# A change to a kernel

A Trainium2 kernel in Tile for eight cores. Each change is traced through the code before it is run; then its result is given, and at the end why.

## The inputs

From the reference program:

~~~python
kernel_name = 'mk_vit_tower_postln_d1_tok_img1024_r4_32d1c8'
~~~

The reference program's inputs, by name, type and shape, before any split over the cores:

~~~text
x: bfloat16 [16, 3, 96, 96]
L0_tok_ln1_w: bfloat16 [768]
L0_tok_W: bfloat16 [256, 768]
L0_tok_ln2_w: bfloat16 [256]
L0_attn_Wq: bfloat16 [2048, 256]
L0_attn_Wk: bfloat16 [2048, 256]
L0_attn_Wv: bfloat16 [2048, 256]
L0_attn_Wo: bfloat16 [256, 2048]
L0_attn_lambda_q1: bfloat16 [8, 128]
L0_attn_lambda_k1: bfloat16 [8, 128]
L0_attn_lambda_q2: bfloat16 [8, 128]
L0_attn_lambda_k2: bfloat16 [8, 128]
L0_attn_rms_scale: bfloat16 [256]
L0_ffn_Wg: bfloat16 [256, 8]
L0_ffn_W1: bfloat16 [8, 256, 352]
L0_ffn_W2: bfloat16 [8, 256, 352]
L0_ffn_W3: bfloat16 [8, 352, 256]
L0_ffn_Ws1: bfloat16 [256, 704]
L0_ffn_Ws2: bfloat16 [256, 704]
L0_ffn_Ws3: bfloat16 [704, 256]
~~~

## The kernel

This version passes the check below.

~~~python
import math
import ml_dtypes
import numpy as np
import concourse.tile as tile
from concourse import mybir
BF = mybir.dt.bfloat16
F32 = mybir.dt.float32
FH = mybir.dt.float16
ACT = mybir.ActivationFunctionType
ALU = mybir.AluOpType
AX = mybir.AxisListType
CORES = ("core_a", "core_b", "hbm")
G8 = [list(range(8))]
EPS = 1e-5
T = 72
LAMBDA_INIT = 0.8 - 0.6 * math.exp(-0.3)
SCALING = 1.0 / math.sqrt(128.0)
def input_shard_spec():
    return {
        "x": (CORES, None, None, None),
        "L0_tok_W": (CORES, None),
        "L0_attn_Wq": (CORES, None),
        "L0_attn_Wk": (CORES, None),
        "L0_attn_Wv": (CORES, None),
        "L0_attn_Wo": (None, CORES),
        "L0_attn_lambda_q1": (CORES, None),
        "L0_attn_lambda_k1": (CORES, None),
        "L0_attn_lambda_q2": (CORES, None),
        "L0_attn_lambda_k2": (CORES, None),
    }
def _posemb():
    dim = 256
    y, x = np.meshgrid(np.arange(6, dtype=np.float32), np.arange(6, dtype=np.float32), indexing="ij")
    omega = np.arange(dim // 4, dtype=np.float32) / np.float32(dim // 4 - 1)
    omega = (1.0 / np.float32(10000.0) ** omega).astype(np.float32)
    y = y.reshape(-1)[:, None] * omega[None, :]
    x = x.reshape(-1)[:, None] * omega[None, :]
    pe = np.concatenate([np.sin(x), np.cos(x), np.sin(y), np.cos(y)], axis=1).astype(np.float32)
    return np.concatenate([pe, pe], axis=0)
def _perm():
    m = np.zeros((128, 272), np.float32)
    m[:, 0:128] = np.eye(128)
    for b in range(2):
        for c in range(3):
            for i in range(6):
                for h in range(2):
                    m[((b * 3 + c) * 6 + i) * 2 + h, 128 + ((c * 2 + h) * 2 + b) * 6 + i] = 1.0
    for i in range(2):
        for q in range(36):
            m[64 * i + q, 200 + 36 * i + q] = 1.0
    return m.astype(ml_dtypes.bfloat16)
def kernel(tc: tile.TileContext, ins: dict, outs: list) -> None:
    nc = tc.nc
    out = outs[0]
    PE, V, S, P, SY = nc.tensor, nc.vector, nc.scalar, nc.gpsimd, nc.sync
    pe_d = nc.inline_tensor(_posemb(), name="posemb_tab")
    id_d = nc.inline_tensor(_perm(), name="ident_tab")
    ALLE = {mybir.EngineType.PE, mybir.EngineType.Activation, mybir.EngineType.DVE, mybir.EngineType.SP}
    with (
        tc.sbuf_pool(name="sb", bufs=1) as sb,
        tc.psum_pool(name="ps", bufs=5) as pp,
        tc.psum_pool(name="long", bufs=2) as lpool,
        tc.psum_pool(name="warm", bufs=1) as wp,
        tc.manual_schedule(engines=ALLE),
    ):
        def st(shape, dt, name):
            return sb.tile(shape, dt, name=name)
        def ps(shape, dt, name):
            return pp.tile(shape, dt, name=name, tag="bank")
        def psl(shape, dt, name):
            return lpool.tile(shape, dt, name=name, tag="lbank")
        xs = st([72, 8, 96], BF, "xs")
        SY.dma_start(out=xs[:], in_=ins["x"][:].flatten().rearrange("(q p w) -> q p w", q=72, p=8))
        idp = st([128, 272], BF, "idp")
        S.dma_start(out=idp[:], in_=id_d[:])
        idb = idp[:, 0:128]
        wn = st([32, 768], BF, "wn")
        SY.dma_start(out=wn[:], in_=ins["L0_tok_W"][:, :])
        vecs = st([6, 128], BF, "vecs")
        S.dma_start(out=vecs[:], in_=ins["L0_tok_ln1_w"].rearrange("(a b) -> a b", b=128))
        wqn = st([128, 2, 256], BF, "wqn")
        wkn = st([128, 2, 256], BF, "wkn")
        wvn = st([128, 2, 256], BF, "wvn")
        won = st([128, 2, 256], BF, "won")
        for w, k in ((wqn, "q"), (wkn, "k"), (wvn, "v"), (won, "o")):
            SY.dma_start(out=w[:], in_=ins["L0_attn_W" + k].rearrange("(c p) d -> p c d", p=128))
        vec2 = st([6, 128], BF, "vec2")
        P.dma_start(out=vec2[0:2, :], in_=ins["L0_attn_rms_scale"].rearrange("(a b) -> a b", b=128))
        g2 = st([T, 256], BF, "g2")
        pe = st([T, 256], F32, "pe")
        SY.dma_start(out=g2[:], in_=ins["L0_tok_ln2_w"][:].partition_broadcast(T))
        SY.dma_start(out=pe[:], in_=pe_d[:])
        for i, k in enumerate(("q1", "k1", "q2", "k2")):
            SY.dma_start(out=vec2[2 + i : 3 + i, :], in_=ins["L0_attn_lambda_" + k][:, :])
        wg = st([128, 2, 8], BF, "wg")
        SY.dma_start(out=wg[:], in_=ins["L0_ffn_Wg"].rearrange("(c p) d -> p c d", p=128))
        ws1 = st([128, 2, 704], BF, "ws1")
        ws2 = st([128, 2, 704], BF, "ws2")
        ws3 = st([128, 6, 256], BF, "ws3")
        w1 = st([128, 2, 8, 352], BF, "w1")
        w2 = st([128, 2, 8, 352], BF, "w2")
        w3 = st([128, 8, 3, 256], BF, "w3")
        def gate_loads(tile_ap):
            V.memset(tile_ap, 0.0)
        def load_shared():
            SY.dma_start(out=ws1[:], in_=ins["L0_ffn_Ws1"].rearrange("(c p) d -> p c d", p=128))
            SY.dma_start(out=ws2[:], in_=ins["L0_ffn_Ws2"].rearrange("(c p) d -> p c d", p=128))
        def load_up(w, key, e0, ne):
            for c in range(2):
                src = ins[key][e0 : e0 + ne, 128 * c : 128 * c + 128, :].rearrange("e p h -> p e h")
                SY.dma_start(out=w[:, c, e0 : e0 + ne, :], in_=src)
        def load_down(e0, ne):
            for k in range(2):
                src = ins["L0_ffn_W3"][e0 : e0 + ne, 128 * k : 128 * k + 128, :].rearrange("e p d -> p e d")
                SY.dma_start(out=w3[:, e0 : e0 + ne, k, :], in_=src)
            src = ins["L0_ffn_W3"][e0 : e0 + ne, 256:352, :].rearrange("e p d -> p e d")
            SY.dma_start(out=w3[0:96, e0 : e0 + ne, 2, :], in_=src)
        def load_shared_down():
            SY.dma_start(out=ws3[:, 0:5, :], in_=ins["L0_ffn_Ws3"][0:640, :].rearrange("(c p) d -> p c d", p=128))
            SY.dma_start(out=ws3[0:64, 5, :], in_=ins["L0_ffn_Ws3"][640:704, :])
        load_shared()
        junk = st([128, 512], BF, "junk")
        V.memset(junk[:], 1.0)
        ones = junk[:, 0:128]
        on32 = st([128, 128], F32, "on32")
        P.memset(on32[:], 1.0)
        S.preload_act_table_set("natural_log_exp_and_others")
        avg = st([128, 128], BF, "avg")
        V.memset(avg[:], 1.0 / 256)
        epc = st([128, 1], F32, "epc")
        V.memset(epc[:], EPS)
        ablk = [st([128, 8, T], FH, f"ablk{s}") for s in range(2)]
        P.memset(ablk[0][:], 0.0)
        V.memset(ablk[1][:], 0.0)
        wps = wp.tile([128, 512], F32, name="wps")
        def warm(n, cols=512):
            for _ in range(n):
                PE.matmul(wps[:, 0:cols], ones, junk[:, 0:cols], start=True, stop=True)
        warm(4)
        xr = st([72, 6, 8, 16], BF, "xr")
        V.tensor_copy(xr[:], xs[:].rearrange("q p (j w) -> q j p w", j=6))
        gv_ps = ps([128, 6], BF, "gv_ps")
        wt_ps = ps([128, 6, 32], BF, "wt_ps")
        for dc in range(6):
            PE.transpose(wt_ps[:, dc, :], wn[:, 128 * dc : 128 * dc + 128], idb[0:32, 0:32])
        PE.transpose(gv_ps[:], vecs[:], idb[0:6, 0:6])
        gv = st([128, 6], F32, "gv")
        V.tensor_scalar_mul(gv[:], gv_ps[:], -1.0)
        wm = st([128, 6, 32], FH, "wm")
        V.tensor_tensor(wm[:], wt_ps[:], gv[:].unsqueeze(2).to_broadcast([128, 6, 32]), ALU.mult)
        wa = st([128, 8, 6, 32], FH, "wa")
        with tc.collective(replica_groups=G8, shared_outs=[wa[:]], sems=1) as cc:
            inc = cc.remote_dma_broadcast_einops(wa[:], wm[:], remote_sem=cc.sems[0], repeat="R p c f -> S p R c f")
            cc.wait_inc(cc.sems[0], inc, acquire=[wa[:]])
        xt_ps = ps([128, 6, 12, 6], F32, "xt_ps")
        for j in range(6):
            PE.matmul(xt_ps[:, :, :, j], xr[:, j].rearrange("q p w -> q (p w)"), idp[0:72, 128:200], start=True, stop=True)
        xt = st([128, 6, T], BF, "xt")
        S.copy(xt[:], xt_ps[:].rearrange("p a b j -> p a (b j)"))
        warm(1)
        def wtrans_pe(src, nm):
            t_ps = ps([128, 2, 256], BF, nm + "_ps")
            for c in range(2):
                for ec in range(2):
                    PE.transpose(t_ps[:, c, 128 * ec : 128 * ec + 128], src[:, ec, 128 * c : 128 * c + 128], idb)
            return t_ps
        tq = wtrans_pe(wqn, "wqT")
        mu_ps = ps([128, T], F32, "mu_ps")
        for dc in range(6):
            PE.matmul(mu_ps[:], avg[:], xt[:, dc, :], start=dc == 0, stop=dc == 5)
        xc = st([128, 6, T], FH, "xc")
        xq = st([128, 6, T], BF, "xq")
        V.scalar_tensor_tensor(xc[:], mu_ps[:].unsqueeze(1).to_broadcast([128, 6, T]), 1.0 / 3, xt[:], ALU.mult, ALU.subtract)
        wqT = st([128, 2, 256], FH, "wqT")
        wkT = st([128, 2, 256], FH, "wkT")
        wvT = st([128, 2, 256], FH, "wvT")
        woT = st([128, 2, 256], FH, "woT")
        tk = wtrans_pe(wkn, "wkT")
        tv = wtrans_pe(wvn, "wvT")
        S.copy(wqT[:], tq[:])
        S.activation(xq[:], xc[:], ACT.Square)
        S.copy(wkT[:], tk[:])
        S.copy(wvT[:], tv[:])
        idh = st([128, 128], FH, "idh")
        V.tensor_copy(idh[:], idb)
        warm(3)
        z_ps = psl([T, 256], F32, "z_ps")
        for dc in range(6):
            PE.matmul(z_ps[:], xc[:, dc, :], wa[:, :, dc, :], start=dc == 0, stop=dc == 5)
        q_ps = psl([T, 1], F32, "q_ps")
        for dc in range(6):
            PE.matmul(q_ps[:], xq[:, dc, :], ones[:, 0:1], start=dc == 0, stop=dc == 5)
        epx = st([T, 1], F32, "epx")
        to = wtrans_pe(won, "woT")
        gw_ps = ps([128, 6], BF, "gw_ps")
        PE.transpose(gw_ps[:], vec2[:], idb[0:6, 0:6])
        rsc = st([128, 2], F32, "rsc")
        def ln_stats(src, eps_ap, nm):
            stt = st([T, 6], F32, nm + "_st")
            V.bn_stats(stt[:], src)
            if nm == "l2":
                V.tensor_scalar(epx[:], q_ps[:], EPS / 768, EPS * EPS, ALU.mult, ALU.add)
            mv = st([T, 2], F32, nm + "_mv")
            V.bn_aggr(mv[:], stt[:])
            lnv = st([T, 1], F32, nm + "_ln")
            S.activation(lnv[:], mv[:, 1:2], ACT.Ln, bias=eps_ap)
            r = st([T, 1], F32, nm + "_r")
            S.activation(r[:], lnv[:], ACT.Exp, scale=-0.5)
            return mv, r
        mv, r = ln_stats(z_ps[:], epx[:], "l2")
        zt = st([T, 256], F32, "zt")
        V.scalar_tensor_tensor(zt[:], z_ps[:], mv[:, 0:1], g2[:], ALU.subtract, ALU.mult)
        hb = st([T, 256], FH, "hb")
        V.scalar_tensor_tensor(hb[:], zt[:], r[:], pe[:], ALU.mult, ALU.add)
        lv = st([128, 6], F32, "lv")
        V.tensor_copy(lv[:], gw_ps[:])
        lp = st([128, 2], F32, "lp")
        V.tensor_tensor(lp[:], lv[:, 2::2], lv[:, 3::2], ALU.mult)
        V.tensor_scalar_mul(rsc[:], lv[:, 0:2], 1.0 - LAMBDA_INIT)
        warm(6)
        def gather_T(src, nm):
            t_ps = ps([128, 2, T], FH, nm + "_ps")
            for c in range(2):
                PE.transpose(t_ps[:, c, :], src[:, 128 * c : 128 * c + 128], idh[0:T, 0:T])
            mine = st([128, 2, T], FH, nm + "_mine")
            V.tensor_copy(mine[:], t_ps[:])
            al = st([128, 8, 2, T], FH, nm + "_all")
            with tc.collective(replica_groups=G8, shared_outs=[al[:]], sems=1) as cc:
                inc = cc.remote_dma_broadcast_einops(al[:], mine[:], remote_sem=cc.sems[0], repeat="R p c f -> S p R c f")
                cc.wait_inc(cc.sems[0], inc, acquire=[al[:]])
            return mine, al
        _, ha = gather_T(hb, "h")
        gate_loads(w1[0:1, 0, 0, 0:1])
        load_up(w1, "L0_ffn_W1", 0, 4)
        load_up(w1, "L0_ffn_W1", 4, 4)
        load_up(w2, "L0_ffn_W2", 0, 4)
        load_up(w2, "L0_ffn_W2", 4, 4)
        ls_ps = ps([128, 2], F32, "ls_ps")
        PE.matmul(ls_ps[:], on32[:], lp[:], start=True, stop=True)
        le = st([128, 2], F32, "le")
        for c in range(2):
            S.mul(woT[:, c, :], to[:, c, :], rsc[:, c : c + 1])
        S.activation(le[:], ls_ps[:], ACT.Exp)
        warm(3)
        m_ps = ps([128, 2, 256], F32, "m_ps")
        for c in range(2):
            for ec in range(2):
                PE.matmul(m_ps[:, c, :], wvn[:, ec, 128 * c : 128 * c + 128], woT[:, ec, :], start=ec == 0, stop=ec == 1)
        mm_ = st([128, 2, 256], FH, "mm")
        S.copy(mm_[:], m_ps[:])
        s_ps = [psl([128, 8, 36], F32, f"s{s}_ps") for s in range(2)]
        V.memset(s_ps[0][:], 0.0)
        V.memset(s_ps[1][:], 0.0)
        warm(2)
        nl = st([128, 1], F32, "nl")
        V.scalar_tensor_tensor(nl[:], le[:, 1:2], -LAMBDA_INIT, le[:, 0:1], ALU.add, ALU.subtract)
        den = st([128, 1], F32, "den")
        V.scalar_tensor_tensor(den[:], nl[:], -1.0, nl[:], ALU.mult, ALU.max)
        V.tensor_scalar(den[:], den[:], 1.0, None, ALU.add)
        il = st([128, 1], F32, "il")
        V.reciprocal(il[:], den[:])
        sel = [st([128, T], FH, f"sel{s}") for s in range(2)]
        V.tensor_scalar(sel[0][:], idp[:, 200:272], il[:], None, ALU.mult)
        V.tensor_scalar(sel[1][:], idp[:, 200:272], il[:], nl[:], ALU.mult, ALU.mult)
        leps = st([128, 1], F32, "leps")
        V.tensor_scalar(leps[:], il[:], il[:], EPS, ALU.mult, ALU.mult)
        qk = {n: st([128, 8, T], FH, n) for n in ("q0", "k0", "q1", "k1")}
        vT = st([128, 2, 8, T], FH, "vT")
        vw = st([T, 8, 256], FH, "vw")
        gm = st([T, 8, T], FH, "gm")
        def proj(n, hf, eng):
            sl = slice(4 * hf, 4 * hf + 4)
            w = {"q": wqT, "k": wkT, "v": wvT}[n[0]]
            sx = int(n[1])
            a_ps = ps([128, 4, T], F32, f"{n}_ps")
            for c in range(2):
                PE.matmul(a_ps[:], w[:, c, 128 * sx : 128 * sx + 128], ha[:, sl, c, :], start=c == 0, stop=c == 1)
            dst = vT[:, sx, sl, :] if n[0] == "v" else qk[n][:, sl, :]
            if eng is S:
                S.copy(dst, a_ps[:])
            else:
                eng.tensor_copy(dst, a_ps[:])
        def vw_bank(b):
            v_ps = ps([T, 2, 256], F32, "v_ps")
            for k in range(2):
                for c in range(2):
                    PE.matmul(v_ps[:, k, :], ha[:, 2 * b + k, c, :], mm_[:, c, :], start=c == 0, stop=c == 1)
            return v_ps
        def vw_evac(b, v_ps):
            S.copy(vw[:, 2 * b : 2 * b + 2, :], v_ps[:])
        def gram(hf, eng):
            g_ps = ps([T, 4, T], F32, "g_ps")
            for k in range(4):
                for ec in range(2):
                    PE.matmul(g_ps[:, k, :], vT[:, ec, 4 * hf + k, :], vT[:, ec, 4 * hf + k, :], start=ec == 0, stop=ec == 1)
            if eng is S:
                S.mul(gm[:, 4 * hf : 4 * hf + 4, :], g_ps[:], 1.0 / 256)
            else:
                eng.tensor_scalar_mul(gm[:, 4 * hf : 4 * hf + 4, :], g_ps[:], 1.0 / 256)
        mx = st([128, 2, 8], F32, "mx")
        dd = st([128, 2, 8, 36], F32, "dd")
        prob = st([128, 2, 8, 36], FH, "prob")
        sm = st([128, 2, 8], F32, "sm")
        rr = st([128, 2, 8], F32, "rr")
        A, B, AB = slice(0, 4), slice(4, 8), slice(0, 8)
        def scores(s):
            q, k = qk[f"q{s}"], qk[f"k{s}"]
            for R in range(8):
                for i in range(2):
                    PE.matmul(s_ps[s][64 * i : 64 * i + 36, R, :], q[:, R, 36 * i : 36 * i + 36], k[:, R, 36 * i : 36 * i + 36], start=True, stop=True)
        def smax(s, sl):
            V.reduce_max(mx[:, s, sl], s_ps[s][:, sl], axis=AX.X)
        def ssub(s, sl):
            n = sl.stop - sl.start
            V.tensor_tensor(dd[:, s, sl], s_ps[s][:, sl], mx[:, s, sl].unsqueeze(2).to_broadcast([128, n, 36]), ALU.subtract)
        def ex(s, sl):
            S.activation(prob[:, s, sl], dd[:, s, sl], ACT.Exp, scale=SCALING)
        def ssum(s, sl):
            V.reduce_sum(sm[:, s, sl], prob[:, s, sl], axis=AX.X)
        def norm(s, sl, eng):
            n = sl.stop - sl.start
            for i in range(2):
                eng.tensor_tensor(
                    ablk[s][64 * i : 64 * i + 36, sl, 36 * i : 36 * i + 36],
                    prob[64 * i : 64 * i + 36, s, sl],
                    rr[64 * i : 64 * i + 36, s, sl].unsqueeze(2).to_broadcast([36, n, 36]),
                    ALU.mult,
                )
        proj("q0", 0, S)
        proj("k0", 0, V)
        proj("q0", 1, S)
        proj("k0", 1, V)
        proj("q1", 0, S)
        proj("k1", 0, V)
        scores(0)
        smax(0, AB)
        proj("q1", 1, S)
        proj("k1", 1, S)
        ssub(0, AB)
        ex(0, AB)
        proj("v0", 0, S)
        scores(1)
        proj("v1", 0, S)
        smax(1, A)
        smax(1, B)
        ssub(1, A)
        ssub(1, B)
        ssum(0, AB)
        V.reciprocal(rr[:, 0], sm[:, 0])
        norm(0, AB, P)
        proj("v0", 1, S)
        ex(1, A)
        ex(1, B)
        proj("v1", 1, S)
        gram(0, S)
        gram(1, S)
        ssum(1, A)
        ssum(1, B)
        V.reciprocal(rr[:, 1], sm[:, 1])
        norm(1, A, V)
        norm(1, B, V)
        v_ps = [vw_bank(b) for b in range(4)]
        for b in range(4):
            vw_evac(b, v_ps[b])
        at = st([T, 8, T], FH, "at")
        at_ps = [ps([T, 4, T], F32, f"at_ps{hf}") for hf in range(2)]
        ga_ps = [psl([T, 4, T], F32, f"ga_ps{hf}") for hf in range(2)]
        pr = st([T, 8, T], FH, "pr")
        y_ps = [None] * 4
        def at_mm(hf):
            for k in range(4):
                for s in range(2):
                    PE.matmul(at_ps[hf][:, k, :], ablk[s][:, 4 * hf + k, :], sel[s][:], start=s == 0, stop=s == 1)
        def ga_mm(hf):
            for k in range(4):
                R = 4 * hf + k
                PE.matmul(ga_ps[hf][:, k, :], gm[:, R, :], at[:, R, :], start=True, stop=True)
        def y_bank(b):
            y_ps[b] = ps([T, 2, 256], F32, "y_ps")
            for k in range(2):
                PE.matmul(y_ps[b][:, k, :], at[:, 2 * b + k, :], vw[:, 2 * b + k, :], start=True, stop=True)
        at_mm(0)
        V.tensor_copy(at[:, A], at_ps[0][:])
        at_mm(1)
        ga_mm(0)
        S.copy(at[:, B], at_ps[1][:])
        V.tensor_tensor(pr[:, A], at[:, A], ga_ps[0][:], ALU.mult)
        y_bank(0)
        ga_mm(1)
        V.tensor_tensor(pr[:, B], at[:, B], ga_ps[1][:], ALU.mult)
        y_bank(1)
        y_bank(2)
        ss_ps = ps([T, 8], F32, "ss_ps")
        for R in range(8):
            PE.matmul(ss_ps[:, R : R + 1], pr[:, R, :], ones[0:T, 0:1], start=True, stop=True)
        y_bank(3)
        ssc = st([T, 8], F32, "ssc")
        V.tensor_scalar(ssc[:], ss_ps[:], 0.0, None, ALU.max)
        lnr = st([T, 8], F32, "lnr")
        S.activation(lnr[:], ssc[:], ACT.Ln, bias=leps[0:T])
        ri = st([T, 8], F32, "ri")
        S.activation(ri[:], lnr[:], ACT.Exp, scale=-0.5)
        ysend = st([T, 8, 256], FH, "ysend")
        V.tensor_tensor(ysend[:, 0:2, :], y_ps[0][:], ri[:, 0:2].unsqueeze(2).to_broadcast([T, 2, 256]), ALU.mult)
        for k in range(2):
            S.mul(ysend[:, 2 + k, :], y_ps[1][:, k, :], ri[:, 2 + k : 3 + k])
        V.tensor_tensor(ysend[:, 4:6, :], y_ps[2][:], ri[:, 4:6].unsqueeze(2).to_broadcast([T, 2, 256]), ALU.mult)
        S.mul(ysend[:, 6, :], y_ps[3][:, 0, :], ri[:, 6:7])
        V.tensor_scalar(ysend[:, 7, :], y_ps[3][:, 1, :], ri[:, 7:8], None, ALU.mult)
        gate_loads(w3[0:1, 0, 0, 0:1])
        gate_loads(ws3[0:1, 0, 0:1])
        load_shared_down()
        load_down(0, 8)
        yr = st([T, 8, 256], FH, "yr")
        with tc.collective(replica_groups=G8, shared_outs=[yr[:]], sems=1) as cc:
            inc = cc.remote_dma_broadcast_einops(yr[:], ysend[:], remote_sem=cc.sems[0], rearrange="R p S f -> S p R f")
            cc.wait_inc(cc.sems[0], inc, acquire=[yr[:]])
        a_ps = ps([T, 256], F32, "acc_ps")
        PE.matmul(a_ps[:], idh[0:T, 0:T], hb[:], start=True, stop=False)
        warm(7)
        for R in range(8):
            PE.matmul(a_ps[:], idh[0:T, 0:T], yr[:, R, :], start=False, stop=R == 7)
        mv2, r2 = ln_stats(a_ps[:], epc[0:T], "lm")
        S.preload_act_table_set("silu_and_others")
        h2b = st([T, 256], FH, "h2b")
        V.tensor_scalar(h2b[:], a_ps[:], mv2[:, 0:1], r2[:], ALU.subtract, ALU.mult)
        warm(7)
        ht_ps = ps([128, 2, T], FH, "ht_ps")
        for c in range(2):
            PE.transpose(ht_ps[:, c, :], h2b[:, 128 * c : 128 * c + 128], idh[0:T, 0:T])
        h2m = st([128, 2, T], FH, "h2m")
        V.tensor_copy(h2m[:], ht_ps[:])
        lg_ps = ps([T, 8], F32, "lg_ps")
        for c in range(2):
            PE.matmul(lg_ps[:], h2m[:, c, :], wg[:, c, :], start=c == 0, stop=c == 1)
        def shared_chunk(m):
            n = 128 if m < 5 else 64
            sl = slice(128 * m, 128 * m + n)
            return (lambda c: ws1[:, c, sl]), (lambda c: ws2[:, c, sl]), None, (lambda d: ws3[0:n, m, 128 * d : 128 * d + 128]), n
        def expert_chunk(e, k):
            n = 128 if k < 2 else 96
            sl = slice(128 * k, 128 * k + n)
            return (lambda c: w1[:, c, e, sl]), (lambda c: w2[:, c, e, sl]), e, (lambda d: w3[0:n, e, k, 128 * d : 128 * d + 128]), n
        groups = [
            [shared_chunk(m) for m in range(5)],
            [shared_chunk(5)],
            [expert_chunk(e, k) for e in range(0, 3) for k in range(2)],
            [expert_chunk(e, 2) for e in range(0, 4)],
            [expert_chunk(e, k) for e in range(3, 6) for k in range(2)],
            [expert_chunk(e, k) for e in range(6, 8) for k in range(2)],
            [expert_chunk(e, 2) for e in range(4, 8)],
        ]
        NG = len(groups)
        sg = [st([128, len(g), T], BF, f"sg{i}") for i, g in enumerate(groups)]
        hid = [st([128, len(g), T], BF, f"hid{i}") for i, g in enumerate(groups)]
        h2g = st([128, 8, 2, T], FH, "h2g")
        fT = [psl([128, T], F32, f"fT{d}") for d in range(2)]
        def up_g(i):
            g, n = groups[i], groups[i][0][4]
            g_ps = ps([128, len(g), T], F32, f"g_ps{i}")
            for k, ch in enumerate(g):
                for c in range(2):
                    PE.matmul(g_ps[0:n, k, :], ch[0](c), h2m[:, c, :], start=c == 0, stop=c == 1)
            S.activation(sg[i][0:n], g_ps[0:n], ACT.Silu)
        def up_u(i):
            g, n = groups[i], groups[i][0][4]
            u_ps = ps([128, len(g), T], F32, f"u_ps{i}")
            for k, ch in enumerate(g):
                for c in range(2):
                    rhs = h2m[:, c, :] if ch[2] is None else h2g[:, ch[2], c, :]
                    PE.matmul(u_ps[0:n, k, :], ch[1](c), rhs, start=c == 0, stop=c == 1)
            V.tensor_tensor(hid[i][0:n], sg[i][0:n], u_ps[0:n], ALU.mult)
        def down(i):
            g, n = groups[i], groups[i][0][4]
            for k, ch in enumerate(g):
                for d in range(2):
                    PE.matmul(fT[d][:], ch[3](d), hid[i][0:n, k, :], start=i == 0 and k == 0, stop=i == NG - 1 and k == len(g) - 1)
        up_g(0)
        up_g(1)
        top = st([T, 8], F32, "top")
        V.max(top[:], lg_ps[:])
        nb = st([T, 1], F32, "nb")
        V.tensor_scalar(nb[:], top[:, 0:1], top[:, 1:2], -0.5, ALU.add, ALU.mult)
        msk = st([T, 8], F32, "msk")
        V.tensor_scalar(msk[:], lg_ps[:], top[:, 1:2], 0.5, ALU.is_ge, ALU.mult)
        th = st([T, 8], F32, "th")
        S.activation(th[:], lg_ps[:], ACT.Tanh, bias=nb[:])
        gw = st([T, 8], FH, "gw")
        V.scalar_tensor_tensor(gw[:], th[:], 1.0, msk[:], ALU.add, ALU.mult)
        up_u(0)
        up_u(1)
        up_g(2)
        up_g(3)
        for hf in range(2):
            wb_ps = ps([128, 4, T], F32, "wb_ps")
            for k in range(4):
                e = 4 * hf + k
                PE.matmul(wb_ps[:, k, :], gw[:, e : e + 1].to_broadcast([T, 128]), idh[0:T, 0:T], start=True, stop=True)
            V.tensor_tensor(
                h2g[:, 4 * hf : 4 * hf + 4, :, :],
                h2m[:].unsqueeze(1).to_broadcast([128, 4, 2, T]),
                wb_ps[:].unsqueeze(2).to_broadcast([128, 4, 2, T]),
                ALU.mult,
            )
        up_g(4)
        down(0)
        down(1)
        up_g(5)
        up_g(6)
        S.preload_act_table_set("natural_log_exp_and_others")
        up_u(2)
        up_u(3)
        up_u(4)
        down(2)
        up_u(5)
        down(3)
        up_u(6)
        for i in range(4, NG):
            down(i)
        fts = st([128, 2, T], BF, "fts")
        S.copy(fts[:, 0, :], fT[0][:])
        V.tensor_copy(fts[:, 1, :], fT[1][:])
        f_ps = ps([T, 256], F32, "fin_ps")
        for d in range(2):
            PE.matmul(f_ps[:, 128 * d : 128 * d + 128], idh[0:T, 0:T], h2b[:, 128 * d : 128 * d + 128], start=True, stop=False)
            PE.matmul(f_ps[:, 128 * d : 128 * d + 128], fts[:, d, :], idb, start=False, stop=True)
        mv3, r3 = ln_stats(f_ps[:], epc[0:T], "lf")
        o = st([T, 256], BF, "o")
        V.tensor_scalar(o[:], f_ps[:], mv3[:, 0:1], r3[:], ALU.subtract, ALU.mult)
        oa = st([T, 8, 256], BF, "oa")
        with tc.collective(replica_groups=G8, shared_outs=[oa[:]], sems=1) as cc:
            inc = cc.remote_dma_broadcast_einops(oa[:], o[:], remote_sem=cc.sems[0], repeat="R p f -> S p R f")
            cc.wait_inc(cc.sems[0], inc, acquire=[oa[:]])
        SY.dma_start(out=out.rearrange("(r b) t d -> (b t) r d", r=8), in_=oa[:])
~~~

## The check

Each version is built for the chip and then run in the instruction-level simulator with its race detector on. The run must end, and the outputs must be finite and agree with the reference within bounds. A version can fail by a data race, a semaphore race, a deadlock, NaN or inf, wrong values, a read of memory that it has not written, or a refusal by the build. The simulator fills memory that was never written with NaN and refuses most reads of bytes that still belong to an earlier tile. Tile gives a tile its slot at its first write; tiles of one tag take their slots in the order in which the code first writes them, while other ready work may be reordered; a deadlock over slots is found when the kernel is built.

## Change 1, to the kernel above

~~~diff
--- before.py
+++ after.py
@@ -137,17 +137,14 @@
             for _ in range(n):
                 PE.matmul(wps[:, 0:cols], ones, junk[:, 0:cols], start=True, stop=True)
         warm(4)
+        warm(1, 320)
         xr = st([72, 6, 8, 16], BF, "xr")
         V.tensor_copy(xr[:], xs[:].rearrange("q p (j w) -> q j p w", j=6))
-        gv_ps = ps([128, 6], BF, "gv_ps")
         wt_ps = ps([128, 6, 32], BF, "wt_ps")
         for dc in range(6):
             PE.transpose(wt_ps[:, dc, :], wn[:, 128 * dc : 128 * dc + 128], idb[0:32, 0:32])
-        PE.transpose(gv_ps[:], vecs[:], idb[0:6, 0:6])
-        gv = st([128, 6], F32, "gv")
-        V.tensor_scalar_mul(gv[:], gv_ps[:], -1.0)
         wm = st([128, 6, 32], FH, "wm")
-        V.tensor_tensor(wm[:], wt_ps[:], gv[:].unsqueeze(2).to_broadcast([128, 6, 32]), ALU.mult)
+        S.copy(wm[:], wt_ps[:])
         wa = st([128, 8, 6, 32], FH, "wa")
         with tc.collective(replica_groups=G8, shared_outs=[wa[:]], sems=1) as cc:
             inc = cc.remote_dma_broadcast_einops(wa[:], wm[:], remote_sem=cc.sems[0], repeat="R p c f -> S p R c f")
@@ -155,6 +152,10 @@
         xt_ps = ps([128, 6, 12, 6], F32, "xt_ps")
         for j in range(6):
             PE.matmul(xt_ps[:, :, :, j], xr[:, j].rearrange("q p w -> q (p w)"), idp[0:72, 128:200], start=True, stop=True)
+        gv_ps = ps([128, 6], BF, "gv_ps")
+        PE.transpose(gv_ps[:], vecs[:], idb[0:6, 0:6])
+        gv = st([128, 6], F32, "gv")
+        V.tensor_scalar_mul(gv[:], gv_ps[:], -1.0)
         xt = st([128, 6, T], BF, "xt")
         S.copy(xt[:], xt_ps[:].rearrange("p a b j -> p a (b j)"))
         warm(1)
@@ -171,6 +172,10 @@
         xc = st([128, 6, T], FH, "xc")
         xq = st([128, 6, T], BF, "xq")
         V.scalar_tensor_tensor(xc[:], mu_ps[:].unsqueeze(1).to_broadcast([128, 6, T]), 1.0 / 3, xt[:], ALU.mult, ALU.subtract)
+        xg = st([128, 6, T], FH, "xg")
+        for k in range(2):
+            S.mul(xg[:, k, :], xc[:, k, :], gv[:, k : k + 1])
+        V.tensor_tensor(xg[:, 2:6, :], xc[:, 2:6, :], gv[:, 2:6].unsqueeze(2).to_broadcast([128, 4, T]), ALU.mult)
         wqT = st([128, 2, 256], FH, "wqT")
         wkT = st([128, 2, 256], FH, "wkT")
         wvT = st([128, 2, 256], FH, "wvT")
@@ -183,10 +188,10 @@
         S.copy(wvT[:], tv[:])
         idh = st([128, 128], FH, "idh")
         V.tensor_copy(idh[:], idb)
-        warm(3)
+        warm(2)
         z_ps = psl([T, 256], F32, "z_ps")
         for dc in range(6):
-            PE.matmul(z_ps[:], xc[:, dc, :], wa[:, :, dc, :], start=dc == 0, stop=dc == 5)
+            PE.matmul(z_ps[:], xg[:, dc, :], wa[:, :, dc, :], start=dc == 0, stop=dc == 5)
         q_ps = psl([T, 1], F32, "q_ps")
         for dc in range(6):
             PE.matmul(q_ps[:], xq[:, dc, :], ones[:, 0:1], start=dc == 0, stop=dc == 5)
@@ -217,7 +222,7 @@
         lp = st([128, 2], F32, "lp")
         V.tensor_tensor(lp[:], lv[:, 2::2], lv[:, 3::2], ALU.mult)
         V.tensor_scalar_mul(rsc[:], lv[:, 0:2], 1.0 - LAMBDA_INIT)
-        warm(6)
+        warm(5)
         def gather_T(src, nm):
             t_ps = ps([128, 2, T], FH, nm + "_ps")
             for c in range(2):
@@ -352,16 +357,16 @@
         ex(1, A)
         ex(1, B)
         proj("v1", 1, S)
+        v_ps = [vw_bank(0), vw_bank(1)]
         gram(0, S)
         gram(1, S)
+        for b in range(2):
+            vw_evac(b, v_ps[b])
         ssum(1, A)
         ssum(1, B)
         V.reciprocal(rr[:, 1], sm[:, 1])
         norm(1, A, V)
         norm(1, B, V)
-        v_ps = [vw_bank(b) for b in range(4)]
-        for b in range(4):
-            vw_evac(b, v_ps[b])
         at = st([T, 8, T], FH, "at")
         at_ps = [ps([T, 4, T], F32, f"at_ps{hf}") for hf in range(2)]
         ga_ps = [psl([T, 4, T], F32, f"ga_ps{hf}") for hf in range(2)]
@@ -379,52 +384,61 @@
             y_ps[b] = ps([T, 2, 256], F32, "y_ps")
             for k in range(2):
                 PE.matmul(y_ps[b][:, k, :], at[:, 2 * b + k, :], vw[:, 2 * b + k, :], start=True, stop=True)
+        v_ps += [vw_bank(2)]
         at_mm(0)
         V.tensor_copy(at[:, A], at_ps[0][:])
         at_mm(1)
+        S.copy(at[:, B], at_ps[1][:])
         ga_mm(0)
-        S.copy(at[:, B], at_ps[1][:])
+        v_ps += [vw_bank(3)]
+        vw_evac(2, v_ps[2])
         V.tensor_tensor(pr[:, A], at[:, A], ga_ps[0][:], ALU.mult)
+        ga_mm(1)
         y_bank(0)
-        ga_mm(1)
         V.tensor_tensor(pr[:, B], at[:, B], ga_ps[1][:], ALU.mult)
         y_bank(1)
-        y_bank(2)
+        vw_evac(3, v_ps[3])
         ss_ps = ps([T, 8], F32, "ss_ps")
         for R in range(8):
             PE.matmul(ss_ps[:, R : R + 1], pr[:, R, :], ones[0:T, 0:1], start=True, stop=True)
+        y_bank(2)
         y_bank(3)
+        ysend = st([T, 8, 258], FH, "ysend")
+        V.tensor_copy(ysend[:, 0:2, 0:256], y_ps[0][:])
         ssc = st([T, 8], F32, "ssc")
         V.tensor_scalar(ssc[:], ss_ps[:], 0.0, None, ALU.max)
         lnr = st([T, 8], F32, "lnr")
         S.activation(lnr[:], ssc[:], ACT.Ln, bias=leps[0:T])
-        ri = st([T, 8], F32, "ri")
-        S.activation(ri[:], lnr[:], ACT.Exp, scale=-0.5)
-        ysend = st([T, 8, 256], FH, "ysend")
-        V.tensor_tensor(ysend[:, 0:2, :], y_ps[0][:], ri[:, 0:2].unsqueeze(2).to_broadcast([T, 2, 256]), ALU.mult)
-        for k in range(2):
-            S.mul(ysend[:, 2 + k, :], y_ps[1][:, k, :], ri[:, 2 + k : 3 + k])
-        V.tensor_tensor(ysend[:, 4:6, :], y_ps[2][:], ri[:, 4:6].unsqueeze(2).to_broadcast([T, 2, 256]), ALU.mult)
-        S.mul(ysend[:, 6, :], y_ps[3][:, 0, :], ri[:, 6:7])
-        V.tensor_scalar(ysend[:, 7, :], y_ps[3][:, 1, :], ri[:, 7:8], None, ALU.mult)
+        S.copy(ysend[:, 2:4, 0:256], y_ps[1][:])
+        S.activation(ysend[:, :, 256:257].rearrange("t r f -> t (r f)"), lnr[:], ACT.Exp, scale=-0.5)
+        V.tensor_copy(ysend[:, 4:6, 0:256], y_ps[2][:])
+        S.copy(ysend[:, 6:8, 0:256], y_ps[3][:])
         gate_loads(w3[0:1, 0, 0, 0:1])
         gate_loads(ws3[0:1, 0, 0:1])
         load_shared_down()
         load_down(0, 8)
-        yr = st([T, 8, 256], FH, "yr")
+        yr = st([T, 8, 258], FH, "yr")
         with tc.collective(replica_groups=G8, shared_outs=[yr[:]], sems=1) as cc:
             inc = cc.remote_dma_broadcast_einops(yr[:], ysend[:], remote_sem=cc.sems[0], rearrange="R p S f -> S p R f")
             cc.wait_inc(cc.sems[0], inc, acquire=[yr[:]])
         a_ps = ps([T, 256], F32, "acc_ps")
         PE.matmul(a_ps[:], idh[0:T, 0:T], hb[:], start=True, stop=False)
-        warm(7)
+        warm(8)
+        dg = st([T, 8, T], FH, "dg")
+        for sl in (A, B):
+            V.tensor_tensor(
+                dg[:, sl],
+                idh[0:T, 0:T].unsqueeze(1).to_broadcast([T, 4, T]),
+                yr[:, sl, 256:257].to_broadcast([T, 4, T]),
+                ALU.mult,
+            )
         for R in range(8):
-            PE.matmul(a_ps[:], idh[0:T, 0:T], yr[:, R, :], start=False, stop=R == 7)
+            PE.matmul(a_ps[:], dg[:, R, :], yr[:, R, 0:256], start=False, stop=R == 7)
         mv2, r2 = ln_stats(a_ps[:], epc[0:T], "lm")
         S.preload_act_table_set("silu_and_others")
         h2b = st([T, 256], FH, "h2b")
         V.tensor_scalar(h2b[:], a_ps[:], mv2[:, 0:1], r2[:], ALU.subtract, ALU.mult)
-        warm(7)
+        warm(6)
         ht_ps = ps([128, 2, T], FH, "ht_ps")
         for c in range(2):
             PE.transpose(ht_ps[:, c, :], h2b[:, 128 * c : 128 * c + 128], idh[0:T, 0:T])
~~~

### Trace

1. The hunks in order.
 - Prologue: adds `warm(1, 320)`. `gv_ps` moves behind `xt_ps` (tag "bank"). `wm` becomes `S.copy(wm[:], wt_ps[:])`.
 - Centring: new `xg` [128,6,72] FH, written on S (k=0,1) and V (2:6). `z_ps` now takes `xg`. Two warm counts drop by one.
 - Values: `vw_bank(0)`, `vw_bank(1)` move before `gram`, with their evacuations after it. Banks 2 and 3 are interleaved with `at_mm` and `ga_mm`. `S.copy(at[:, B])` and the `y_bank` calls are reordered.
 - Send: `ysend` and `yr` grow from 256 to 258 columns. Plain copies fill 0:256, the Exp writes 256:257, and `ri` is gone.
 - Receive: new `dg` [T,8,T] FH replaces the identity as stationary operand, and the moving operand is `yr[:, R, 0:256]`. Warm counts become 8 and 6.

2. Is the sign of z kept? `xc` is mean minus x, because `avg` = 1/256 over 768 values gives 3·mean, then times 1/3. `gv` is −w, so `xg` = w·(x − mean). Formerly `xc` was multiplied by `wm` = −w·W. The contraction over the 768 inputs is identical. `q_ps` still uses squares of `xc`. Values agree up to rounding.

3. Is every `xg` byte written before `z_ps` reads it? S writes chunks 0 and 1 with a [128,1] scale, and V writes 2 to 5 with a broadcast of `gv[:, 2:6]`. That covers 6 chunks, and Tile draws the edges. Both V inputs lie in SBUF at partition 0. `S.copy` reads BF from PSUM and writes SBUF, which is legal for ScalarE.

4. Do the early bank slots close? First writes run `wt_ps`, `xt_ps`, `gv_ps`, `tq`, `mu_ps` for five slots. `tk` needs one back: `S.copy(wm...)` is the first traced S reader and waits only for the `wt_ps` transposes. `tv` can take `xt_ps` after the `xt` copy, and `to` can take `gv_ps` after the V multiply. On S, the `xg` multiplies wait for `xc`, hence for `mu_ps`, which PE writes before `tk`. No PE instruction waits for one behind it. The `z_ps` and `q_ps` pair uses the two "lbank" slots as before.

5. Could the middle order run out of banks?
 - Trip at gram: `v_ps[0]`, `v_ps[1]` live, plus a `g_ps` that S empties. Both gram banks together make four at most. Then the two evacuations release theirs.
 - Next come `v_ps[2]`, `at_ps0`, `at_ps1`, `v_ps[3]`: four. V and S empty the `at_ps` pair, and S empties `v_ps[2]`. `y_ps[0]` takes the fifth slot, and `y_ps[1]` takes one already released.
 - Last: `y_ps[0]`, `y_ps[1]`, `ss_ps`, `y_ps[2]`, `y_ps[3]` are exactly five. The fifth needs `v_ps[3]`, and `vw_evac(3, v_ps[3])` stands before `ss_ps`, depending only on an earlier PE bank.
 `ga_ps0` and `ga_ps1` need the `s_ps` slots, whose last readers are the `ssub` calls. No cycle over slots appears.

6. Is any `vw` or `at` slice read before its write? `y_bank(0)` and `y_bank(1)` use `vw[0:4]`, from the two early evacuations. `y_bank(2)` uses 4:6 after `vw_evac(2)`. `y_bank(3)` uses 6:8 after `vw_evac(3)`. `ga_mm(1)` reads `at[:, B]`, now copied earlier. These reads have their writers before them.

7. Does the deferred normalisation give the same sum? Sender column 256 for destination S is exp(−0.5·`lnr`[:,S]). After the exchange, `yr[t, R, 256]` holds sender R's factor for this core's token t. `dg[:, R, :]` is identity times that factor per partition, so `dg.T @ yr` scales row t. The group opens with `hb`, start=True, and closes at R=7; `warm(8)` writes only `wps`. With ssc ≥ 0 and `leps` = il²·1e-5, the factor is at most about 316·(1+|nl|), inside fp16 for ordinary lambda. Rounding moves by about one fp16 step.

8. Is the Exp output view legal? `ysend[:, :, 256:257]` has r step 258, count 8, and f count 1. Merging (r f) is one stride of 258, element 256 onward, at 2-byte alignment. The handling of a unit dimension by the rearrange helper is not printed; mathematically the merge is valid. The input `lnr` is [T,8], so shapes match.

9. Who writes all of `ysend`? Its shape is [72, 8, 258]. The four copies write `0:256` for rows 0:2, 2:4, 4:6, 6:8. The Exp writes column 256 of all eight rows. Column 257, bytes 514 and 515 of each 516-byte row, has no writer in the kernel: no memset names `ysend`.

10. Is column 257 read? `cc.remote_dma_broadcast_einops(yr[:], ysend[:], ...)` takes the whole tile, so the first row r=0 reads bytes 0..515, a middle row likewise, and r=7 too: 72·8 = 576 never-written halfwords per core. They arrive in `yr[:, :, 257]`. Compute reads of `yr` take `256:257` and `0:256`, so nothing numeric consumes the pad.

11. Does the unused pad close the suspicion? It keeps the NaN out of `a_ps` and the final output, so wrong values do not follow. The read itself still occurs in the transfer. By contrast `V.memset(s_ps[0][:], 0.0)` fills rows 36:64 and 100:128 whose results `norm` never uses, so the surrounding kernel initialises bytes that are merely read. How strictly the simulator treats a DMA source that holds fill is not shown.

12. Space: `xg` 864 B, `dg` 1152 B, two tiles +32 B each, less `ri` 32 B, about 2 KiB per partition. The large weight tiles sum to roughly 45 KiB, far from the usable ≈208 KiB.

13. Weighing: slots, arithmetic, operand placement and ordering trace clean. The only concrete fault is the exchange reading the unwritten column 257 of `ysend`, present on every schedule and every core. The forecast is a failure for a read of never-written memory at that transfer; the main doubt is that a byte-copying transfer of an unused pad may be tolerated.

Verdict before the run: it reads memory that it has not written, or goes out of bounds (chance of passing: 42 in 100).

### Result

The version read memory that it had not written, or went out of bounds.

~~~text
concourse.bass_interp.WorkerFailure: Worker process crashed during simulation: 1 (exit code 1), 2 (exit code 1), 3 (exit code 1), 4 (exit code 1), 7 (exit code 1)
Worker 1 raised RuntimeError: Attempt to read data for sbuf tensor ysend_546 (id: 77) accessed memory that's partially uninitialized
(The other workers' errors are in this exception's `raised`, and on stderr.)
~~~

## Trying a fix

Steps 9 and 10 found it: worker 1's "partially uninitialized" tensor `ysend_546` is `ysend`, whose column 257 has no writer yet is sent whole. A repair that keeps the width of 258 and still sends the whole tile has to write that column on all 72 partitions and 8 rows before the exchange.

~~~diff
--- before.py
+++ after.py
@@ -405,4 +405,5 @@
         y_bank(3)
         ysend = st([T, 8, 258], FH, "ysend")
+        V.memset(ysend[:, :, 257:258], 0.0)
         V.tensor_copy(ysend[:, 0:2, 0:256], y_ps[0][:])
         ssc = st([T, 8], F32, "ssc")
~~~

The four copies, the Exp and the memset now cover columns 0:256, 256 and 257, so the exchange reads only written bytes. The memset waits for no other tile and adds no bytes and no PSUM slot, so it cannot close a cycle. The remaining risk is what the crash hid: the received factor column, the `dg` products in FH and the final bounds have not run yet. Steps 2 and 7 argue that these agree, which outweighs the doubt. Chance of passing: 90 in 100.

The patched version passed the check.

The run confirms that column 257 of `ysend` needed a writer and that the later parts, hidden by the crash, pass; the patched version was not run on a chip. The patch removes the read of unwritten bytes, since the send now takes only written ones; the values that compute uses do not change, so beyond that read it only quiets the check. Writing the column at a width of 258 was one repair and not the only possible one: a send that leaves column 257 out, or tiles of 257 columns, would also take no unwritten byte. It gives up nothing of the change: it adds one memset on V, which the send must follow, and still sends the pad. No other printed place needs mending, as the exchange fills all of `yr`.

## Why change 1 failed

The deciding rule is the stated check: most reads of never-written memory fail, and the message shows that this also holds here, where the reader is a transfer and no compute uses the value. The kernel before the change was protected by a 256-column tile that its products filled completely.

On a chip the code shows no harm: stale bytes would land in `yr[:, :, 257]`, while compute reads only `0:256` and `256:257`. Only the checker objects (chip not run).

The trace in hindsight. The forecast was right, and for the right cause. Steps 9 and 10 decided it, and both hold. Their count of 576 halfwords agrees with the code, as does the growth in step 12: 864 + 1152 + 64 − 32 = 2048 bytes.

Step 11 left open whether a transfer of unused padding is tolerated; the message settles that it is refused. Step 8 rested on the unprinted rearrange helper; the patched version keeps that view and passed, so the view is accepted. The same pass clears the deferred scaling of step 7 in the simulator, and the slot orders of steps 4 and 5 were already cleared when the kernel was built; the chip was not run.

To carry over. When a change widens a tile that a transfer reads, list the columns each write covers and compare them with all that the transfer reads; for the check, padding that no compute reads still counts as read by the transfer.
